# A change to a kernel

A Trainium2 kernel in raw Bass. Each change is traced through the code before it is run; then its result is given, and at the end why.

## The inputs

From the reference program:

~~~python
kernel_name = 'mk_seq_postln_d2_jaxref_r8_37ae21'
~~~

The reference program's inputs, by name, type and shape:

~~~text
L0_attn_x: float32 [4, 1024, 128]
L0_attn_t: float32 [512, 128]
L0_ffn_w_shared_in: float32 [128, 256]
L0_ffn_w_shared_out: float32 [128, 128]
L0_ffn_w1_shared: float32 [128, 256]
L0_ffn_w2: float32 [8, 128, 128]
L0_ffn_w_gate: float32 [128, 8]
L0_ffn_gate_bias: float32 [8]
L1_attn_phazor: float32 [128, 2]
L1_attn_phazor_init: float32 [128, 2]
L1_attn_last_conv_re: float32 [128]
L1_attn_last_conv_im: float32 [128]
L1_ffn_w_shared_in: float32 [128, 256]
L1_ffn_w_shared_out: float32 [128, 128]
L1_ffn_w1_shared: float32 [128, 256]
L1_ffn_w2: float32 [8, 128, 128]
L1_ffn_w_gate: float32 [128, 8]
L1_ffn_gate_bias: float32 [8]
~~~

## The kernel

This version passes the check below. Parts that the changes do not touch are left out, as marked.

~~~python
import itertools
import numpy as np
import concourse.bass as bass
from concourse import mybir
from contextlib import ExitStack
F32 = mybir.dt.float32
ALU = mybir.AluOpType
ACT = mybir.ActivationFunctionType
AX = mybir.AxisListType
ADD, SUB, MUL = ALU.add, ALU.subtract, ALU.mult
P = 128
BATCH, TIME = 4, 1024
TAPS = 512
CHUNKS = TIME // P
WIDE = BATCH * P
HALF = WIDE // 2
GROUP = 512
TILES = GROUP // P
EXPERTS = 8
HALF_EXPERTS = EXPERTS // 2
EPS = 1e-5
# ... lines 22 to 25 left out
ROOT_P = float(1.0 / np.sqrt(P))
GROUPS = 2 * BATCH
UNITS = 2 * GROUPS
ROUTES = 2 * BATCH
NT = 2 * TILES
LAST = UNITS - 1
PARTS = 2
PART_AT = [0, TILES - 1, TILES]
LOGITS = NT * EXPERTS
STRIP = 32
STRIPS = P // STRIP
STRIP_TOKENS = NT * P // STRIPS
DOUBLINGS = 10
# ... lines 39 to 69 left out
FWD_PARTS = [(0, 4), (4, 8), (8, LOADED)]
FWD_SLOT = {3: (0, 1, 1, 14), 1: (2, 3, 3, 15), 5: (4, 5, 5, 16), 2: (6, 17, 7, 18), 4: (8, 19, 9, 20), 0: (10, 11, 12, 13)}
INV_SLOT = {3: (0, 1, 14, 0), 1: (2, 3, 3, 15), 5: (4, 5, 5, 16), 2: (6, 7, 17, 18), 4: (8, 9, 19, 20), 0: (10, 11, 12, 13)}
def loaded(matrices, slots):
    m = np.zeros((P, LOADED, P), np.float32)
    for k, four in slots.items():
        for which, slot in enumerate(four):
# ... lines 77 to 79 left out
def in_parts(rows, parts):
    return np.concatenate([rows[:, lo:hi].reshape(-1) for lo, hi in parts])
def constants():
    return {
        "fwd": in_parts(loaded(forward_matrices(), FWD_SLOT), FWD_PARTS),
        "inv": loaded(inverse_matrices(), INV_SLOT),
        "ident": np.eye(P, dtype=np.float32),
# ... lines 87 to 93 stand in the diff
U_READY = {1: "v1", 5: "v5", 3: "v3", 2: "v20", 4: "v40", 0: "v41"}
ROUTES_OF = [(0, 1), (2,), (3,), (4,), (5,), (6,), (7,)]
ROUTE_OF = {batch: r for r, batches in enumerate(ROUTES_OF) for batch in batches}
# ... lines 97 to 99 left out
X_ORDER = [0, 2, 6, 4, 1, 5, 7, 3]
X_PARTS = [(0, 4), (4, 7), (7, 8)]
T_ORDER = [0, 1, 3, 2]
T_READY = {1: "V1", 5: "V5", 3: "V3", 2: "re2", 4: "re4", 0: "k6"}
# ... lines 104 to 113 stand in the diff
def ln1_piece(k):
    return k if k < 2 else k // 2 + 1
TURNS = [[(turn[0], int(turn[1])) for turn in turns] for turns in (
# ... lines 117 to 138 left out
def build(nc, d, out):
    ctx = ExitStack()
    with ctx:
        def sb(name, shape, dt=F32):
            return ctx.enter_context(nc.sbuf_tensor(name, shape, dt))
        def sem(name):
            return ctx.enter_context(nc.semaphore(name))
        xy = sb("xy", [P, 2, CHUNKS, HALF])
        def y_at(batch, first, count):
            return xy[:, batch // 2, first:first + count, batch % 2 * P:(batch % 2 + 1) * P]
        def y_chunk(batch, chunk):
            return xy[:, batch // 2, chunk, batch % 2 * P:(batch % 2 + 1) * P]
        def home(n, first=0, count=TILES):
            return y_at(n % GROUPS // 2, n % 2 * TILES + first, count)
# ... lines 153 to 156 left out
            return [ap[:, i * size:(i + 1) * size] for i in range(n)]
        def tile_at(half, at, other=None):
            area = (first, second)[half][:, 0:10240].rearrange("p (i c) -> p i c", c=HALF)
# ... lines 160 to 167 stand in the diff
        spec = [[[f[28 + 2 * k + i] for i in range(2)] for k in range(BLOCKS)] for f in flat]
        prod = [[second[:, 10240 + (2 * r + i) * GROUP:10240 + (2 * r + i + 1) * GROUP] for i in range(2)] for r in range(2)]
        fwd = third[:, 0:3072].rearrange("p (n c) -> p n c", c=P)
        inv = third[:, 3072:6144].rearrange("p (n c) -> p n c", c=P)
        filt = third[:, 6144:8704].rearrange("p (n c) -> p n c", c=P)
        t_in = filt[:, 0:4]
        t_w = filt[:, 4:8]
        t_u = filt[:, 8:20].rearrange("p (k i) c -> p k i c", k=BLOCKS)
        t_spec = sb("t_spec", [P, 4 + 3 * (BLOCKS - 1), P])
        wbc = [first[:, i * 4096:(i + 1) * 4096].rearrange("p (e c) -> p e c", e=EXPERTS) for i in range(2)]
# ... lines 178 to 182 left out
        zT = blocks(second[:, 11264:12288], 2, GROUP)
        hs_more = sb("hs_more", [P, 2 * GROUP])
        hs = (blocks(third[:, 0:3072], 6, GROUP) + blocks(third[:, 6144:8704], 5, GROUP) + blocks(hs_more[:], 2, GROUP)
# ... lines 186 to 192 stand in the diff
        w_gate = [sb(f"w_gate{l}", [P, STRIP]) for l in range(2)]
        bias = [sb(f"bias{l}", [P, 1]) for l in range(2)]
        logit_rows = sb("logit_rows", [P, STRIP_TOKENS])
        w_mean = [sb(f"w_mean{l}", [P, 1 + EXPERTS]) for l in range(2)]
        xT = [sb(f"xT{k}", [P, GROUP]) for k in range(GROUPS)]
        shifted, expo, key, pick = (sb(n, [P, 2 * NT, EXPERTS]) for n in ("shifted", "expo", "key", "pick"))
        gate = sb("gate", [P, 4, EXPERTS, TILES])
        gateT = [sb(f"gateT{i}", [4 * EXPERTS * TILES, P]) for i in range(2)]
        peak, total, rtotal, top, peak2, top2 = (sb(n, [P, 2 * NT]) for n in ("peak", "total", "rtotal", "top", "peak2", "top2"))
        junk = [xT[4 + e // 3][:, e % 3 * P:(e % 3 + 1) * P] for e in range(1 + EXPERTS)]
        ssq, ve, rs = ([sb(f"{n}{i}", [P, TILES]) for i in range(2)] for n in ("ssq", "ve", "rs"))
        nm3, ssq3, ve3, rs3, sh3 = ([sb(f"{n}{i}", [P, TILES]) for i in range(2)]
# ... lines 205 to 209 left out
        half_neg, half_pos = sb("half_neg", [P, NT]), sb("half_pos", [P, 1])
# ... lines 211 to 217 left out
        factor = [xT[GROUPS - 2][:], xT[GROUPS - 1][:]]
        def table_tmp(j):
            return xT[4][:, 0:1 << j], xT[5][:, 0:1 << j]
        ps = [ctx.enter_context(nc.psum_tensor(f"ps{i}", [P, GROUP], F32)) for i in range(8)]
        def block_bank(half, kind, i):
            return ps[BANKS[half][TURNS[half].index((kind, i))]]
        t_ps = [ps[4], ps[5]]
# ... lines 225 to 230 stand in the diff
        r_turned = [ps[2][:, 0:2 * P] if r == 1 else route_ps[:, 2 * P:4 * P] for r in range(ROUTES)]
        def r_logit(r):
            return r_turned[r].rearrange("p (h j s) -> p j h s", h=2, j=STRIPS)[:, :, :, 0:EXPERTS]
        r_key, r_rest = route_ps[:, 0:2 * LOGITS], route_ps[:, 2 * LOGITS:4 * LOGITS]
        r_gateT = route_ps[:, 4 * LOGITS:4 * LOGITS + P]
        gates = nc.dram_tensor("gates", (ROUTES, 2 * EXPERTS * TILES, P), F32).ap()
        x_loaded = [[sem(f"x_loaded{h}_{n}") for n in range(len(X_PARTS))] for h in range(2)]
        t_loaded, param_loaded = sem("t_loaded"), sem("param_loaded")
        fwd_loaded = [sem(f"fwd_loaded{i}") for i in range(3)]
        fwd_made, inv_made = sem("fwd_made"), sem("inv_made")
        inv_loaded, const_loaded = sem("inv_loaded"), sem("const_loaded")
        weights_loaded = [sem(f"weights_loaded{l}") for l in range(2)]
        set_up, padded, rows_set = sem("set_up"), sem("padded"), sem("rows_set")
        tab_sums, factored = sem("tab_sums"), sem("factored")
        dve_t, fwd_step = sem("dve_t"), [sem(f"fwd_step{h}") for h in range(2)]
        unity_made, sums_done, sums_kept = sem("unity_made"), sem("sums_done"), sem("sums_kept")
        t_block, x_block, t_kept = sem("t_block"), sem("x_block"), sem("t_kept")
        products, spectra, z_block, z_kept = sem("products"), sem("spectra"), sem("z_block"), sem("z_kept")
        dve_inv, pool_inv = [sem(f"dve_inv{h}") for h in range(2)], sem("pool_inv")
        inv_scaled = sem("inv_scaled")
        pool_col, pool_tab, act_tab = sem("pool_col"), sem("pool_tab"), sem("act_tab")
        dve_ln1, pool_ln1 = sem("dve_ln1"), sem("pool_ln1")
        normed1 = [sem(f"normed1_{k}") for k in range(GROUPS)]
        mean_found, centred = sem("mean_found"), sem("centred")
        ch_ready, ch_copied = sem("ch_ready"), sem("ch_copied")
        logits_done, logits_kept, logits_turned = sem("logits_done"), sem("logits_kept"), sem("logits_turned")
# ... lines 257 to 268 stand in the diff
        def load_x(engine, half, part):
# ... lines 270 to 276 stand in the diff
        def load_fwd(engine, part):
            lo, hi = FWD_PARTS[part]
            source = d["fwd"][P * P * lo:P * P * hi].rearrange("(p n c) -> p n c", p=P, c=P)
            engine.dma_start(fwd[:, lo:hi], source).then_inc(fwd_loaded[part], 16)
# ... lines 281 to 289 left out
        def _(sp):
            sp.dma_start(t_in, d["L0_attn_t"]).then_inc(t_loaded, 16)
# ... lines 292 to 299 left out
            sp.dma_start(ident[:], d["ident"]).then_inc(const_loaded, 16)
            sp.dma_start(rank[:], d["rank"]).then_inc(const_loaded, 16)
            for l in range(2):
                name = f"L{l}_ffn_"
                sp.dma_start(w_sin[l][:], d[name + "w_shared_in"]).then_inc(weights_loaded[l], 16)
                sp.dma_start(w_rin[l][:], d[name + "w1_shared"]).then_inc(weights_loaded[l], 16)
                sp.dma_start(w_out[l][:, 0], d[name + "w_shared_out"]).then_inc(weights_loaded[l], 16)
                sp.dma_start(w_out[l][:, 1:], d[name + "w2"].rearrange("e h c -> h e c")).then_inc(weights_loaded[l], 16)
                sp.wait_ge(padded, 4)
                sp.dma_start(w_gate[l][:, 0:EXPERTS], d[name + "w_gate"]).then_inc(weights_loaded[l], 16)
                for j in range(STRIPS):
                    sp.dma_start(bias[l][STRIP * j:STRIP * j + EXPERTS],
                                 d[name + "gate_bias"].rearrange("(p o) -> p o", o=1)).then_inc(weights_loaded[l], 16)
            def write_gates(r):
                sp.wait_ge(gate_copied, r + 1)
# ... lines 315 to 326 stand in the diff
                    sp.wait_ge(gate_written[ROUTE_OF[r] % 2], 16 * (ROUTE_OF[r] // 2 + 1))
                if n >= 2:
                    sp.wait_ge(scaled, EXPERTS * (n - 2) + HALF_EXPERTS)
                spread_part(n, r, g, 0)
                if n >= 2:
                    sp.wait_ge(scaled, EXPERTS * (n - 1))
                spread_part(n, r, g, 1)
            def store(n):
                sp.wait_ge(normed, n + 1)
                b, g = (n - GROUPS) // 2, n % 2
                sp.dma_start(out_dram[:, b, g], home(n)).then_inc(stored, 16)
# ... lines 338 to 341 left out
            for n in range(UNITS):
# ... lines 343 to 345 left out
                while spread < min(n + 4, written):
                    spread_gates(spread)
                    spread += 1
# ... lines 349 to 354 stand in the diff
        def _(pe):
            mm = nc.tensor.matmul
            def filter_block(i):
                k = ORDER[i]
                pe.wait_ge(dve_t, after(T_DVE, T_READY[k]))
                if i >= 2:
                    pe.wait_ge(t_kept, 2 * (i - 1))
                for o in range(2):
                    for q in range(2):
                        if k == 0:
                            last_ = mm(t_ps[i % 2][:, (2 * o + q) * P:(2 * o + q + 1) * P], fwd[:, FWD_SLOT[0][2 * q + o], :],
                                       t_u[:, 0, q, :], start=True, stop=True)
                        else:
                            last_ = mm(t_ps[i % 2][:, o * P:(o + 1) * P], fwd[:, FWD_SLOT[k][2 * o + q], :], t_u[:, k, q, :],
                                       start=(q == 0), stop=(q == 1))
                last_.then_inc(t_block, 1)
# ... lines 371 to 383 left out
            def transform_block(half, kind, i, between=None, pieces=1):
                k, turn = ORDER[i], TURNS[half].index((kind, i))
                bank_free(half, turn)
                if kind == "f":
                    if half and k in SUMMED:
                        pe.wait_ge(sums_kept, SUMMED.index(k) + 1)
                    else:
                        pe.wait_ge(fwd_step[half], after(FWD1, "v01") if half and k == 0 else after(FWD, U_READY[k]))
                    matrices, slots, source, done = fwd, FWD_SLOT[k], u[half][k], x_block
                else:
                    if k:
                        pe.wait_ge(spectra, spectra_after(half, i))
                    else:
                        pe.wait_ge(products, 2 * (6 * half + i + 1))
                    matrices, slots, source, done = inv, INV_SLOT[k], spec[half][k], z_block
                for o in range(2):
                    target = block_bank(half, kind, i)[:, o * HALF:(o + 1) * HALF]
                    if k == 0 and kind == "f":
                        last_ = mm(target, matrices[:, slots[2 * o], :], source[o], start=True, stop=True)
                        continue
                    for piece, q in itertools.product(range(pieces), range(2)):
                        at = slice(piece * HALF // pieces, (piece + 1) * HALF // pieces)
                        rows = prod[i % 2][q][:, o * HALF:(o + 1) * HALF] if k == 0 else source[q]
                        last_ = mm(target[:, at], matrices[:, slots[2 * o + q], :], rows[:, at], start=(q == 0), stop=(q == 1))
                    if o == 0 and between:
                        between()
                last_.then_inc(done, 1)
# ... lines 411 to 418 stand in the diff
                last_.then_inc(sums_done, 1)
            def channels(norm, k):
                turn = CH_TURN[(norm, k)]
                if norm == 1:
                    pe.wait_ge(normed1[k], 1)
                elif norm == 2:
                    pe.wait_ge(normed, k + 1)
                else:
                    pe.wait_ge(normed3, k + 1)
                if turn:
                    pe.wait_ge(ch_copied, turn)
                for t in range(TILES):
                    last_ = nc.tensor.transpose(to_ch[:, t * P:(t + 1) * P], home(k, t, 1).rearrange("p t c -> p (t c)"), ident[:])
                last_.then_inc(ch_ready, 1)
            def tokens3(m):
# ... lines 434 to 436 left out
                for t in range(TILES):
                    last_ = nc.tensor.transpose(to_tok3[:, t * P:(t + 1) * P], zT[m % 2][:, t * P:(t + 1) * P], ident[:])
                last_.then_inc(z_ready, 1)
            def logits(r):
# ... lines 441 to 446 left out
                for j in range(STRIPS):
                    x = xT[2 * (r % BATCH) + j // 2]
                    last_ = mm(r_strips[STRIP * j:STRIP * (j + 1)], w_gate[l][:],
                               x[:, j % 2 * STRIP_TOKENS:(j % 2 + 1) * STRIP_TOKENS], start=True, stop=True)
                last_.then_inc(logits_done, 1)
            def turn_logits(r):
# ... lines 453 to 455 left out
                for h in range(2):
                    last_ = nc.tensor.transpose(r_turned[r][:, h * P:(h + 1) * P], logit_rows[:, h * P:(h + 1) * P], ident[:])
                last_.then_inc(logits_turned, 1)
            def turn_gates(r):
                rows = len(ROUTES_OF[r]) * NT * EXPERTS
# ... lines 461 to 463 left out
            def project(n, target, weights):
                pieces = TILES if n == 0 else 1
                for piece in range(pieces):
                    at = slice(piece * GROUP // pieces, (piece + 1) * GROUP // pieces)
                    last_ = mm(target[:, at], weights, xT[n % GROUPS][:, at], start=True, stop=True)
# ... lines 469 to 505 left out
            def tile_rows(target, n, t):
                l, at = n // GROUPS, slice(t * P, (t + 1) * P)
                mm(target[:, at], h_shared[n % 2][:, at], w_out[l][:, 0], start=True, stop=False)
                for e in range(EXPERTS):
                    if t == 0:
                        pe.wait_ge(scaled, EXPERTS * n + e + 1)
                    last_ = mm(target[:, at], hs[(EXPERTS * n + e) % 16][:, at], w_out[l][:, 1 + e], start=False,
                               stop=(e == EXPERTS - 1))
                return last_
            def experts(n, between):
# ... lines 516 to 524 left out
                for t in range(TILES):
                    last_ = tile_rows(y_ps[n % 2], n, t)
# ... lines 527 to 530 left out
            def last_experts():
# ... lines 532 to 534 left out
                for part in range(PARTS):
                    for t in range(PART_AT[part], PART_AT[part + 1]):
                        last_ = tile_rows(last_y[part], LAST, t)
                    last_.then_inc(y_ready, 1)
            def slot(n):
# ... lines 540 to 571 left out
                if n == LAST:
# ... lines 573 to 575 left out
            def keep_running(count):
                for _ in range(count):
                    mm(to_ch[:, 0:P], idle_rows, idle_rows, start=True, stop=True)
            pe.wait_ge(rows_set, 1)
            keep_running(14)
            pe.wait_ge(fwd_made, 1)
# ... lines 582 to 589 stand in the diff
            transform_block(0, "f", 2)
            pe.wait_ge(fwd_made, 6)
            filter_block(4)
            filter_block(5)
            transform_block(0, "f", 3)
            transform_block(0, "f", 4)
            transform_block(0, "f", 5)
            pe.wait_ge(inv_made, 4)
            transform_block(0, "i", 0, pieces=2)
            for i in range(1, BLOCKS):
                transform_block(0, "i", i)
            transform_block(1, "f", 0)
            transform_block(1, "f", 1)
# ... lines 603 to 614 stand in the diff
            def second_turns():
                channels(1, 2)
                logits(0)
                channels(1, 3)
            transform_block(1, "f", 4, second_turns)
            turn_logits(0)
            logits(1)
            transform_block(1, "i", 0, lambda: turn_logits(1))
            transform_block(1, "i", 1)
            transform_block(1, "i", 2)
            transform_block(1, "f", 5)
            transform_block(1, "i", 3, lambda: turn_gates(0))
# ... lines 627 to 635 left out
        def _(act):
# ... lines 637 to 669 left out
            def scale_differences():
                act.wait_ge(dve_inv[1], after(INV, "rm"))
                rows = tile_at(1, INV_AT["rm"], INV_AT["sm"])
# ... lines 673 to 688 left out
            def normalise1(k):
                b, g = k // 2, k % 2
                act.wait_ge(pool_ln1, (ln1_piece(k) + 1) * 2)
                for t in range(TILES):
                    chunk = g * TILES + t
                    last_ = run(y_chunk(b, chunk), y_chunk(b, chunk), ACT.Identity,
                                bias=sh1[:, b, chunk:chunk + 1], scale=rs1[:, b, chunk:chunk + 1])
                last_.then_inc(normed1[k], 1)
            def copy_channels(norm, k):
                turn = CH_TURN[(norm, k)]
                act.wait_ge(ch_ready, turn + 1)
                if norm == 2:
                    if k >= 4:
                        act.wait_ge(driven, 2 * (k - 3))
                    target = x2T[k % 4]
                else:
# ... lines 705 to 708 left out
                    target = xT[k][:]
# ... lines 710 to 720 left out
            def exponentials(r):
                count = len(ROUTES_OF[r])
                act.wait_ge(dve_gate, gate_steps(r) + 2 * count)
                run(expo[:, 0:count * NT], shifted[:, 0:count * NT], ACT.Exp).then_inc(exp_done, 1)
            def copy_gates(r):
# ... lines 726 to 728 left out
                rows = len(ROUTES_OF[r]) * NT * EXPERTS
                run(gateT[r % 2][0:rows], r_gateT[0:rows], ACT.Copy).then_inc(gate_copied, 1)
            def tile(n, t):
                return home(n, t, 1).rearrange("p t c -> p (t c)")
            def squares(n):
                act.wait_ge(summed, n + 1)
                if n >= 2:
                    act.wait_ge(pool_ve, n - 1)
                for t in range(TILES):
                    last_ = run(tile(n, t), y_ps[n % 2][:, t * P:(t + 1) * P], ACT.Square, scale=ROOT_P,
                                accum_out=ssq[n % 2][:, t:t + 1])
                last_.then_inc(squared, 1)
            def normalise(n):
                act.wait_ge(pool_rs, n + 1)
# ... lines 743 to 760 stand in the diff
                if m >= 2:
                    act.wait_ge(pool_rs3, 2 * (m - 1))
                for t in range(TILES):
                    run(tile(m, t), to_tok3[:, t * P:(t + 1) * P], ACT.Copy, scale=-1.0 / P,
                        accum_out=nm3[m % 2][:, t:t + 1]).then_inc(meant3, 1)
            def squares3(m):
                for t in range(TILES):
                    act.wait_ge(meant3, m * TILES + t + 1)
                    last_ = run(tile(m, t), to_tok3[:, t * P:(t + 1) * P], ACT.Square, bias=nm3[m % 2][:, t:t + 1],
                                accum_out=ssq3[m % 2][:, t:t + 1])
                last_.then_inc(squared3, 1)
            def normalise3(m):
                act.wait_ge(pool_rs3, 2 * (m + 1))
                for t in range(TILES):
                    last_ = run(tile(m, t), to_tok3[:, t * P:(t + 1) * P], ACT.Identity,
                                bias=sh3[m % 2][:, t:t + 1], scale=rs3[m % 2][:, t:t + 1])
                last_.then_inc(normed3, 1)
# ... lines 778 to 857 left out
            keep_filter(3)
            make_forward(2)
            keep_filter(4)
# ... lines 861 to 868 stand in the diff
            centre_weights(1)
            keep_sums(2)
            normalise1(0)
# ... lines 872 to 896 left out
            halve_sums()
            silu(1, 1)
            table_products(7)
# ... lines 900 to 910 stand in the diff
            tt, ts_ = nc.gpsimd.tensor_tensor, nc.gpsimd.tensor_scalar
            for l in range(2):
                nc.gpsimd.memset(w_gate[l][:], 0.0).then_inc(padded, 1)
                nc.gpsimd.memset(bias[l][:], 0.0).then_inc(padded, 1)
            nc.gpsimd.memset(half_neg[:], -0.5).then_inc(set_up, 1)
            nc.gpsimd.memset(eps[:], EPS).then_inc(set_up, 1)
            nc.gpsimd.memset(half_pos[:], 0.5).then_inc(set_up, 1)
            nc.gpsimd.memset(euler[:], float(np.e)).then_inc(set_up, 1)
# ... lines 919 to 944 left out
            def small_table(j):
                tmp = table_tmp(j)
                n, re, im = 1 << j, zr[:, j:j + 1], zi[:, j:j + 1]
                done = 2 + 4 * (DOUBLINGS - 1) + 6 * j
# ... lines 949 to 986 left out
                def at(name, other=None):
                    return tile_at(1, INV_AT[name], other and INV_AT[other])
# ... lines 989 to 1012 left out
            def scale_shift1(piece):
                b, first_, count = LN1_PIECES[piece]
                at = slice(first_, first_ + count)
                pool.wait_ge(dve_ln1, ln1_steps(piece + 1))
                tt(rs1[:, b, at], ve1[:, b, at], half_neg[:, 0:count], ALU.pow).then_inc(pool_ln1, 1)
                pool.wait_ge(pool_ln1, piece * 2 + 1)
                tt(sh1[:, b, at], nm1[:, b, at], rs1[:, b, at], MUL).then_inc(pool_ln1, 1)
            def root(n):
                pool.wait_ge(squared, n + 1)
                tt(ve[n % 2][:], ssq[n % 2][:], eps[:, 0:TILES], ADD).then_inc(pool_ve, 1)
                pool.wait_ge(pool_ve, n + 1)
# ... lines 1024 to 1037 stand in the diff
                pool.wait_ge(pool_ve3, m + 1)
                if m >= 2:
                    pool.wait_ge(normed3, m - 1)
                tt(rs3[m % 2][:], ve3[m % 2][:], half_neg[:, 0:TILES], ALU.pow).then_inc(pool_rs3, 1)
                pool.wait_ge(pool_rs3, 2 * m + 1)
                tt(sh3[m % 2][:], nm3[m % 2][:], rs3[m % 2][:], MUL).then_inc(pool_rs3, 1)
            def drive_state(m):
                lo, hi = m % 2 * GROUP, (m % 2 + 1) * GROUP
# ... lines 1046 to 1050 left out
                tt(drive[0][m % 2], x2T[m % 4], in_re[:, lo:hi], MUL).then_inc(driven, 1)
                tt(drive[1][m % 2], x2T[m % 4], in_im[:, lo:hi], MUL).then_inc(driven, 1)
            def turn_state(m):
                lo, hi = m % 2 * GROUP, (m % 2 + 1) * GROUP
# ... lines 1055 to 1107 left out
            inverse_sums(3)
            table_sums(8)
            inverse_sums(4)
# ... lines 1111 to 1118 stand in the diff
            def filter_sums(piece):
                t = t_in
                A, C, Em, Ep = (t_w[:, i, :] for i in range(4))
                U = t_u
                t0, t1, t2, t3 = (t[:, T_ORDER.index(n), :] for n in range(4))
                if piece == 0:
                    dve.wait_ge(t_loaded, 16)
                    ts_(t0[0:1, :], t0[0:1, :], 1.0, None, ADD).then_inc(dve_t, 1)
                    dve.wait_ge(dve_t, after(T_DVE, "delta"))
                    tt(U[:, 3, 0, :], t0, t2, SUB).then_inc(dve_t, 1)
                    tt(U[:, 3, 1, :], t1, t3, SUB).then_inc(dve_t, 1)
                if piece == 1:
                    stt(A, t2, 0.5, t0, MUL, ADD).then_inc(dve_t, 1)
                    stt(C, t1, 0.5, t3, MUL, ADD).then_inc(dve_t, 1)
                    dve.wait_ge(dve_t, after(T_DVE, "C"))
                    stt(U[:, 1], t[:, 1:4:2], ROOT, t_w[:, 0:2], MUL, ADD).then_inc(dve_t, 1)
                    stt(U[:, 5], t[:, 1:4:2], -ROOT, t_w[:, 0:2], MUL, ADD).then_inc(dve_t, 1)
                if piece == 2:
                    tt(filt[:, 6:18:11], t[:, 0:2], t[:, 2:4], SUB).then_inc(dve_t, 1)
                    tt(filt[:, 7:14:6], t[:, 0:2], t[:, 2:4], ADD).then_inc(dve_t, 1)
                    dve.wait_ge(dve_t, after(T_DVE, "Ep"))
                    stt(U[:, 2, 0, :], U[:, 4, 1, :], 0.5, Em, MUL, ADD).then_inc(dve_t, 1)
                    stt(U[:, 4, 0, :], U[:, 2, 1, :], -0.5, Ep, MUL, ADD).then_inc(dve_t, 1)
                    tt(U[:, 0, 0, :], Ep, U[:, 2, 1, :], ADD).then_inc(dve_t, 1)
                    tt(U[:, 0, 1, :], Em, U[:, 4, 1, :], SUB).then_inc(dve_t, 1)
            def forward_transform(half, piece):
                step = fwd_step[half]
                x = {n: xy[:, half, i] for i, n in enumerate(X_ORDER)}
                def have(part):
                    dve.wait_ge(x_loaded[half][part], 16)
# ... lines 1149 to 1155 stand in the diff
                    return tile.unsqueeze(1).to_broadcast([P, 2, HALF])
                low, high = xy[:, half, 0:2], xy[:, half, 2:4]
                if piece == 0:
                    have(0)
                    tt(at("d06", "d24"), low, high, SUB).then_inc(step, 1)
                    tt(at("E", "D"), low, high, ADD).then_inc(step, 1)
                    have(1)
                    tt(at("s15"), x[1], x[5], ADD).then_inc(step, 1)
                    tt(at("d15"), x[1], x[5], SUB).then_inc(step, 1)
                    own("d15")
                    tt(at("H", "B"), at("s15", "d15"), twice(x[7]), SUB).then_inc(step, 1)
                    have(2)
                    own("H")
                    tt(rows(3, 0, (3, 1)), at("d06", "H"), at("d24", "x3"), SUB).then_inc(step, 1)
                if piece == 1:
                    stt(at("A", "C"), at("d24", "H"), 0.5, at("d06", "x3"), MUL, ADD).then_inc(step, 1)
# ... lines 1172 to 1181 stand in the diff
                    tt(rows(0, 1), at("Em"), at("Ep"), SUB).then_inc(step, 1)
                if piece == 2 and not half:
                    tt(at("F", "G"), at("s15", "d15"), twice(x[7]), ADD).then_inc(step, 1)
                    own("F")
                    tt(at("Fm", "Em"), at("F", "E"), at("D", "x3"), SUB).then_inc(step, 1)
                    tt(at("Fp", "Ep"), at("F", "E"), at("D", "x3"), ADD).then_inc(step, 1)
                if piece == 3:
                    own("Fp")
                    tt(rows(0, 0, (2, 1)), at("Ep", "G"), at("Fp", "d24"), ADD).then_inc(step, 1)
                    stt(rows(2), at("Fm"), 0.5, at("Em"), MUL, ADD).then_inc(step, 1)
                    tt(rows(0, 1, (4, 1)), at("Em", "G"), at("Fm", "d24"), SUB).then_inc(step, 1)
                    stt(rows(4), at("Fp"), -0.5, at("Ep"), MUL, ADD).then_inc(step, 1)
# ... lines 1194 to 1212 left out
                def at(name, other=None):
                    return tile_at(half, INV_AT[name], other and INV_AT[other])
# ... lines 1215 to 1255 left out
            def moments1(piece):
                b, first_, count = LN1_PIECES[piece]
                at, here = slice(first_, first_ + count), slice(b * NT + first_, b * NT + first_ + count)
                stats, sums = stats1[:, here], sums1[:, here]
                done = ln1_steps(piece)
# ... lines 1261 to 1278 left out
            def normalise_rows(k):
                b, g = k // 2, k % 2
                dve.wait_ge(pool_ln1, (ln1_piece(k) + 1) * 2)
                for t in range(TILES):
                    chunk = g * TILES + t
                    last_ = ts_(y_chunk(b, chunk), y_chunk(b, chunk), rs1[:, b, chunk:chunk + 1],
# ... lines 1285 to 1288 left out
            def route_first(r):
                batches = ROUTES_OF[r]
                done, count = gate_steps(r), len(batches) * NT
# ... lines 1292 to 1308 left out
                first_ = 2 * len(batches)
# ... lines 1310 to 1315 left out
            def route_second(r):
                batches = ROUTES_OF[r]
                done, count = gate_steps(r) + 2 * (len(batches) - 1), len(batches) * NT
# ... lines 1319 to 1350 left out
                tt(gate[:, 0:groups].rearrange("p g e t -> p g t e"), key_.rearrange("p (g t) e -> p g t e", t=TILES),
                   over_experts(all_(rtotal)).rearrange("p (g t) e -> p g t e", t=TILES), MUL).then_inc(dve_gate, 1)
            def hidden(n, kind):
                dve.wait_ge(up_done, 2 * n + kind + 1)
                dve.wait_ge(silu_done, 2 * n + kind + 1)
                if kind == 0:
                    target, up = h_shared[n % 2], shared_ps[:]
                else:
                    target = up = routed_ps(n)[:]
                tt(target, up, sil[kind], MUL).then_inc(h_done, 1)
            def scale_rows(n, between):
                dve.wait_ge(h_done, 2 * n + 2)
                rows = routed_ps(n)
                if n == 1:
# ... lines 1365 to 1372 stand in the diff
            def tiles(ap):
                return ap.rearrange("p (t c) -> p t c", c=P)
# ... lines 1375 to 1385 stand in the diff
            def scan(m):
                lo, hi = m % 2 * GROUP, (m % 2 + 1) * GROUP
                dve.wait_ge(pool_col, 13)
                for part in range(2):
# ... lines 1390 to 1394 left out
                    start = state[part][:, lo - 1:lo] if m % 2 else col[:, 10 + part:11 + part]
                    nc.vector.tensor_tensor_scan(state[part][:, lo:hi], col[:, 6:7].to_broadcast([P, GROUP]),
# ... lines 1397 to 1455 left out
            scale_rows(0, {})
            hidden(1, 0)
            hidden(1, 1)
# ... lines 1459 to 1466 stand in the diff
PARAMS = ["L1_attn_phazor", "L1_attn_phazor_init", "L1_attn_last_conv_re", "L1_attn_last_conv_im"]
def laid_out(name, value):
    if name == "L0_attn_x":
        x = value.reshape(2, 2, CHUNKS, P, P).transpose(3, 0, 2, 1, 4)[:, :, X_ORDER]
        x = x.reshape(P, 2, CHUNKS, HALF)
        return np.concatenate([in_parts(x[:, half], X_PARTS) for half in range(2)])
# ... lines 1473 to 1489 left out
~~~

## The check

Each version is built for the chip and then run in the instruction-level simulator with its race detector on. The run must end, and the outputs must be finite and agree with the reference within bounds. A version can fail by a data race, a semaphore race, a deadlock, NaN or inf, wrong values, a read of memory that it has not written, or a refusal by the build. The simulator fills memory that was never written with NaN and refuses most reads of bytes that still belong to an earlier tile. The race detector takes semaphore waits and drains, with what follows from them, as order. Queue order serves between TensorE's matmuls and transposes, except in the row-tile case below; on another engine it does not order a compute instruction's write after an earlier compute instruction's read, whatever the distance. It also counts as data races, when nothing orders them, two engines on one PSUM bank and 32-partition quadrant, reads included; two matmuls from different row tiles of one tiling mode into one bank and quadrant; and two Pool instructions in which different Q7 cores both read or both write the same 16 partitions, the cores being counted from each operand's start partition. A wait on an engine's compute instruction covers its earlier compute instructions. Most reads of SBUF or PSUM bytes last written under another tensor's name are refused, padding included.

## Change 1, to the kernel above

~~~diff
--- before.py
+++ after.py
@@ -87,7 +87,7 @@
         "rank": np.tile(np.arange(EXPERTS, 0, -1, dtype=np.float32), (P, 1, 1)),
     }
 FWD = ["d06", "E", "s15", "d15", "H", "v3", "A", "v1", "v5", "F", "Fm", "Fp", "v21", "v20", "v41", "v40"]
-FWD1 = [*FWD[:FWD.index("v5") + 1], "F", "low", "high", "v00", "v01"]
+FWD1 = [*FWD[:FWD.index("v5") + 1], "F", "S", "low", "high", "v00", "v01"]
 T_DVE = ["delta", "re3", "V3", "A", "C", "V1", "V5", "Em", "Ep", "re2", "re4", "k0", "k6"]
 INV = ["a", "rm", "aR", "g", "p", "m", "um", "e", "o", "ep", "f", "y0", "s", "qr", "qm", "y1", "y4", "y5", "y7"]
 INV_SUMS = INV[INV.index("um") + 1:]
@@ -104,10 +104,7 @@
 def after(steps, name):
     return steps.index(name) + 1
 SUMMED = [2, 4]
-ROW_SUMS = {
-    2: ((("E", 1.0), ("s15", 0.5), ("x7", 0.5), ("D", -0.5), ("x3", -1.0)), (("d15", 1.0), ("x7", 1.0), ("d24", 1.0))),
-    4: ((("E", 1.0), ("x3", 1.0), ("s15", -0.5), ("x7", -0.5), ("D", -0.5)), (("d15", 1.0), ("x7", 1.0), ("d24", -1.0))),
-}
+ROW_SUMS = {2: ((("S", 1.0), ("T", -1.0)), (("G", 1.0), ("d24", 1.0))), 4: ((("S", 1.0), ("T", 1.0)), (("G", 1.0), ("d24", -1.0)))}
 LN1_PIECES = [(0, 0, TILES), (0, TILES, TILES), (1, 0, NT), (2, 0, NT), (3, 0, NT)]
 def ln1_steps(piece):
     return sum(count + 6 for _, _, count in LN1_PIECES[:piece])
@@ -160,8 +157,9 @@
             return area[:, at] if other is None else area[:, at:other + 1:other - at]
         flat = [blocks(a[:, 0:10240], 40, HALF) for a in (first, second)]
         u = [[[f[2 * k + i] for i in range(2)] for k in range(BLOCKS)] for f in flat]
-        FWD_AT = {name: 12 + i for i, name in enumerate((
-            "Fm", "Em", "Fp", "Ep", "s15", "d15", "d06", "d24", "H", "B", "F", "G", "E", "D", "A", "C", "x3"))}
+        FWD_AT = [{name: 12 + i for i, name in enumerate(names)} for names in (
+            ("Fm", "Em", "Fp", "Ep", "s15", "d15", "d06", "d24", "H", "B", "F", "G", "E", "D", "A", "C", "x3"),
+            ("S", "Em", "T", "Ep", "s15", "d15", "d06", "d24", "H", "B", "E", "D", "F", "G", "A", "C", "x3"))]
         INV_AT = {name: at for at, name in zip([*range(12, 28), *range(30, 40)], (
             "p", "uu", "m", "f", "q", "g", "r", "v", "a", "cc", "rm", "sm", "s", "qm", "gv", "qr",
             "aR", "t2", "w", "ep", "t1", "e", "o", "um", "ph", "mh"))}
@@ -186,7 +184,7 @@
               + [second[:, 7168:7680]] + blocks(second[:, 10240:11264], 2, GROUP))
         ident = sb("ident", [P, P])
         rank = sb("rank", [P, 1, EXPERTS])
-        UNITY = {1.0: ident[:], -1.0: filt[:, 0], 0.5: filt[:, 1], -0.5: filt[:, 2]}
+        UNITY = {1.0: ident[:], -1.0: filt[:, 0]}
         w_sin = [sb(f"w_sin{l}", [P, 2 * P]) for l in range(2)]
         w_rin = [sb(f"w_rin{l}", [P, 2 * P]) for l in range(2)]
         w_out = [sb(f"w_out{l}", [P, 1 + EXPERTS, P]) for l in range(2)]
@@ -225,6 +223,7 @@
         gate_ps, shared_ps, y_ps, to_tok3, to_ch, route_ps = ps[0], ps[1], [ps[3], ps[4]], ps[5], ps[6], ps[7]
         idle_rows = xT[GROUPS - 1][:, 0:P]
         last_y = [ps[4], ps[5]]
+        last_sum, last_square = xT[0][:, 0:P + 1], xT[1][:, 0:P + 1]
         def routed_ps(n):
             return to_tok3 if n == 1 else ps[2]
         r_strips = route_ps[:, 0:STRIP_TOKENS]
@@ -257,12 +256,14 @@
         dve_gate, exp_done = sem("dve_gate"), sem("exp_done")
         gate_turned, gate_copied = sem("gate_turned"), sem("gate_copied")
         gate_written = [sem(f"gate_written{i}") for i in range(2)]
+        first_spread = [sem(f"first_spread{pair}") for pair in range(EXPERTS // 2)]
         spread_done = [[sem(f"spread_done{i}_{part}") for part in range(2)] for i in range(2)]
         gate_done, up_done, silu_done, h_done = (sem(n) for n in ("gate_done", "up_done", "silu_done", "h_done"))
         scaled, y_ready, summed = sem("scaled"), sem("y_ready"), sem("summed")
         squared, pool_ve, pool_rs, normed = sem("squared"), sem("pool_ve"), sem("pool_rs"), sem("normed")
         driven, scanned, turned, subbed = sem("driven"), sem("scanned"), sem("turned"), sem("subbed")
         z_ready, z_added = sem("z_ready"), sem("z_added")
+        last_squared, last_normed = sem("last_squared"), sem("last_normed")
         meant3, squared3, pool_ve3, pool_rs3, normed3 = sem("meant3"), sem("squared3"), sem("pool_ve3"), sem("pool_rs3"), sem("normed3")
         stored = sem("stored")
         out_dram = out.rearrange("b (g n p) c -> p b g n c", p=P, g=2)
@@ -270,7 +271,7 @@
             lo, hi = X_PARTS[part]
             target = xy[:, half, lo:hi].rearrange("p n c -> p (n c)")
             if part == 2:
-                target = tile_at(half, FWD_AT["x3"])
+                target = tile_at(half, FWD_AT[half]["x3"])
             first_ = P * HALF * (half * CHUNKS + lo)
             source = d["L0_attn_x"][first_:first_ + P * HALF * (hi - lo)].rearrange("(p c) -> p c", p=P)
             engine.dma_start(target, source).then_inc(x_loaded[half][part], 16)
@@ -315,12 +316,17 @@
                 batches = ROUTES_OF[r]
                 target = gates[batches[0]:batches[-1] + 1].rearrange("r a c -> (r a) c")
                 sp.dma_start(target, gateT[r % 2][0:len(batches) * NT * EXPERTS]).then_inc(gate_written[r % 2], 16)
+            def spread_rows(n, r, g, first_, count, done):
+                first_row = (g * EXPERTS + first_) * TILES
+                rows = gates[r, first_row:first_row + count * TILES].rearrange("a c -> (a c)")
+                target = wbc[n % 2][:, first_:first_ + count]
+                sp.dma_start(target.rearrange("p e c -> p (e c)"), rows.partition_broadcast(P)).then_inc(done, 16)
             def spread_part(n, r, g, part):
-                first_row = (2 * g + part) * HALF_EXPERTS * TILES
-                rows = gates[r, first_row:first_row + HALF_EXPERTS * TILES].rearrange("a c -> (a c)")
-                target = wbc[n % 2][:, part * HALF_EXPERTS:(part + 1) * HALF_EXPERTS]
-                sp.dma_start(target.rearrange("p e c -> p (e c)"), rows.partition_broadcast(P)).then_inc(
-                    spread_done[n % 2][part], 16)
+                if n == 0:
+                    for pair in (2 * part, 2 * part + 1):
+                        spread_rows(n, r, g, 2 * pair, 2, first_spread[pair])
+                    return
+                spread_rows(n, r, g, part * HALF_EXPERTS, HALF_EXPERTS, spread_done[n % 2][part])
             def spread_gates(n):
                 r, g = n // 2, n % 2
                 if g == 0:
@@ -349,6 +355,7 @@
                 if n - 1 >= GROUPS:
                     store(n - 1)
             sp.wait_ge(normed, LAST + 1)
+            sp.wait_ge(last_normed, 1)
             sp.dma_start(out_dram[:, BATCH - 1, 1, 0:PART_AT[1]], home(LAST, 0, PART_AT[1])).then_inc(stored, 16)
             sp.wait_ge(stored, 16 * (GROUPS - 1 + PARTS))
         @block.tensor
@@ -411,8 +418,7 @@
             def add_rows(k, between=None):
                 for o, terms in enumerate(ROW_SUMS[k]):
                     for n, (name, factor_) in enumerate(terms):
-                        rows = xy[:, 1, X_ORDER.index(7)] if name == "x7" else tile_at(1, FWD_AT[name])
-                        last_ = mm(ps[SUMMED.index(k)][:, o * HALF:(o + 1) * HALF], UNITY[factor_], rows,
+                        last_ = mm(ps[SUMMED.index(k)][:, o * HALF:(o + 1) * HALF], UNITY[factor_], tile_at(1, FWD_AT[1][name]),
                                    start=(n == 0), stop=(n == len(terms) - 1))
                         if o == 1 and n == 0 and between:
                             between()
@@ -582,8 +588,9 @@
             filter_block(0)
             filter_block(1)
             keep_running(6)
+            pe.wait_ge(fwd_made, 2)
+            filter_block(2)
             pe.wait_ge(fwd_made, 4)
-            filter_block(2)
             filter_block(3)
             transform_block(0, "f", 0)
             transform_block(0, "f", 1)
@@ -603,12 +610,12 @@
             transform_block(1, "f", 2)
             pe.wait_ge(const_loaded, 16 * 2)
             pe.wait_ge(weights_loaded[0], 16 * (5 + STRIPS))
-            pe.wait_ge(unity_made, 3)
+            pe.wait_ge(unity_made, 1)
             pe.wait_ge(z_kept, 12)
-            pe.wait_ge(fwd_step[1], after(FWD, "A"))
+            pe.wait_ge(fwd_step[1], after(FWD1, "S"))
             add_rows(2)
-            add_rows(4, lambda: channels(1, 0))
-            transform_block(1, "f", 3)
+            add_rows(4)
+            transform_block(1, "f", 3, lambda: channels(1, 0))
             shared_gate(0)
             channels(1, 1)
             shared_up(0)
@@ -743,18 +750,17 @@
                 for t in range(TILES):
                     last_ = run(tile(n, t), y_ps[n % 2][:, t * P:(t + 1) * P], ACT.Copy, scale=rs[n % 2][:, t:t + 1])
                 last_.then_inc(normed, 1)
-            def last_squares(part):
-                act.wait_ge(summed, LAST + part + 1)
-                if part == 0:
-                    act.wait_ge(pool_ve, LAST - 1)
-                for t in range(PART_AT[part], PART_AT[part + 1]):
-                    last_ = run(tile(LAST, t), last_y[part][:, t * P:(t + 1) * P], ACT.Square, scale=ROOT_P,
+            def last_squares():
+                act.wait_ge(summed, LAST + 2)
+                act.wait_ge(pool_ve, LAST - 1)
+                for t in range(PART_AT[1]):
+                    last_ = run(tile(LAST, t), last_y[0][:, t * P:(t + 1) * P], ACT.Square, scale=ROOT_P,
                                 accum_out=ssq[LAST % 2][:, t:t + 1])
                 last_.then_inc(squared, 1)
-            def last_normalise(part):
-                act.wait_ge(pool_rs, LAST + part + 1)
-                for t in range(PART_AT[part], PART_AT[part + 1]):
-                    last_ = run(tile(LAST, t), last_y[part][:, t * P:(t + 1) * P], ACT.Copy, scale=rs[LAST % 2][:, t:t + 1])
+            def last_normalise():
+                act.wait_ge(pool_rs, LAST + 1)
+                for t in range(PART_AT[1] - 1):
+                    last_ = run(tile(LAST, t), last_y[0][:, t * P:(t + 1) * P], ACT.Copy, scale=rs[LAST % 2][:, t:t + 1])
                 last_.then_inc(normed, 1)
             def means3(m):
                 act.wait_ge(z_added, m + 1)
@@ -861,8 +867,7 @@
             keep_filter(5)
             make_inverse()
             act.wait_ge(const_loaded, 16 * 2)
-            for scale in (-1.0, 0.5, -0.5):
-                run(UNITY[scale], ident[:], ACT.Copy, scale=scale).then_inc(unity_made, 1)
+            run(UNITY[-1.0], ident[:], ACT.Copy, scale=-1.0).then_inc(unity_made, 1)
             centre_weights(0)
             for i in range(BLOCKS):
                 keep_inverse(0, i)
@@ -900,11 +905,9 @@
             table_products(8)
             for n in range(UNITS):
                 slot(n)
-            for part in range(PARTS):
-                last_squares(part)
-            for part in range(PARTS):
-                last_normalise(part)
-            act.wait_ge(normed, LAST + PARTS)
+            last_squares()
+            last_normalise()
+            act.wait_ge(last_normed, 2)
             act.dma_start(out_dram[:, BATCH - 1, 1, PART_AT[1]:TILES], home(LAST, PART_AT[1], TILES - PART_AT[1])).then_inc(stored, 16)
         @block.gpsimd
         def _(pool):
@@ -1024,14 +1027,16 @@
                 if n >= 2:
                     pool.wait_ge(normed, n - 1)
                 tt(rs[n % 2][:], ve[n % 2][:], half_neg[:, 0:TILES], ALU.pow).then_inc(pool_rs, 1)
-            def last_root(part):
-                at = slice(PART_AT[part], PART_AT[part + 1])
-                pool.wait_ge(squared, LAST + part + 1)
+            def last_roots():
+                at = slice(0, PART_AT[1])
+                pool.wait_ge(squared, LAST + 1)
                 tt(ve[LAST % 2][:, at], ssq[LAST % 2][:, at], eps[:, at], ADD).then_inc(pool_ve, 1)
-                pool.wait_ge(pool_ve, LAST + part + 1)
-                if part == 0:
-                    pool.wait_ge(normed, LAST - 1)
+                pool.wait_ge(pool_ve, LAST + 1)
+                pool.wait_ge(normed, LAST - 1)
                 tt(rs[LAST % 2][:, at], ve[LAST % 2][:, at], half_neg[:, at], ALU.pow).then_inc(pool_rs, 1)
+                at = slice(PART_AT[1], TILES)
+                pool.wait_ge(last_squared, 1)
+                tt(rs[LAST % 2][:, at], ssq[LAST % 2][:, at], half_neg[:, at], ALU.pow).then_inc(pool_rs, 1)
             def root3(m):
                 pool.wait_ge(squared3, m + 1)
                 ts_(ve3[m % 2][:], ssq3[m % 2][:], 1.0 / P, EPS, MUL, ADD).then_inc(pool_ve3, 1)
@@ -1111,8 +1116,7 @@
             first_state()
             for n in range(UNITS):
                 slot(n)
-            for part in range(PARTS):
-                last_root(part)
+            last_roots()
         @block.vector
         def _(dve):
             tt, ts_, stt = nc.vector.tensor_tensor, nc.vector.tensor_scalar, nc.vector.scalar_tensor_tensor
@@ -1149,7 +1153,7 @@
                 def own(name):
                     dve.wait_ge(step, after(FWD, name))
                 def at(name, other=None):
-                    return tile_at(half, FWD_AT[name], other and FWD_AT[other])
+                    return tile_at(half, FWD_AT[half][name], other and FWD_AT[half][other])
                 def rows(k, i=0, other=None):
                     return tile_at(half, 2 * k + i, other and 2 * other[0] + other[1])
                 def twice(tile):
@@ -1172,10 +1176,12 @@
                     own("A")
                     stt(rows(1, 0, (1, 1)), at("B", "D"), ROOT, at("A", "C"), MUL, ADD).then_inc(step, 1)
                     stt(rows(5, 0, (5, 1)), at("B", "D"), -ROOT, at("A", "C"), MUL, ADD).then_inc(step, 1)
+                if piece == 1 and half:
+                    tt(at("F", "G"), at("s15", "d15"), twice(x[7]), ADD).then_inc(step, 1)
+                    dve.wait_ge(step, after(FWD1, "F"))
+                    stt(at("S", "T"), at("D", "F"), -0.5, at("E", "x3"), MUL, ADD).then_inc(step, 1)
                 if piece == 2 and half:
-                    tt(at("F"), at("s15"), x[7], ADD).then_inc(step, 1)
                     tt(at("Em"), at("E"), at("D"), ADD).then_inc(step, 1)
-                    dve.wait_ge(step, after(FWD1, "F"))
                     tt(at("Ep"), at("F"), at("x3"), ADD).then_inc(step, 1)
                     dve.wait_ge(step, after(FWD1, "high"))
                     tt(rows(0), at("Em"), at("Ep"), ADD).then_inc(step, 1)
@@ -1365,8 +1371,10 @@
                     dve.wait_ge(spectra, spectra_after(1, BLOCKS - 2))
                     dve.wait_ge(z_kept, 24)
                 for e in range(EXPERTS):
-                    if e % HALF_EXPERTS == 0:
-                        dve.wait_ge(spread_done[n % 2][e // HALF_EXPERTS], 16 * (n // 2 + 1))
+                    if n == 0 and e % 2 == 0:
+                        dve.wait_ge(first_spread[e // 2], 16)
+                    if n and e % HALF_EXPERTS == 0:
+                        dve.wait_ge(spread_done[n % 2][e // HALF_EXPERTS], 16 * (n // 2 + n % 2))
                     tt(hs[(EXPERTS * n + e) % 16], rows[:], wbc[n % 2][:, e], MUL).then_inc(scaled, 1)
                     if e in between:
                         between[e]()
@@ -1375,11 +1383,25 @@
             def add_input(n):
                 dve.wait_ge(y_ready, n + 1)
                 tt(tiles(y_ps[n % 2][:]), tiles(y_ps[n % 2][:]), home(n), ADD).then_inc(summed, 1)
-            def last_input(part):
-                lo, hi = PART_AT[part], PART_AT[part + 1]
-                y = tiles(last_y[part][:])[:, lo:hi]
-                dve.wait_ge(y_ready, LAST + part + 1)
-                tt(y, y, home(LAST, lo, hi - lo), ADD).then_inc(summed, 1)
+            def last_tile(t):
+                return home(LAST, t, 1).rearrange("p t c -> p (t c)")
+            def last_inputs():
+                y = tiles(last_y[0][:])[:, 0:PART_AT[1]]
+                nc.vector.memset(last_sum[:, P:P + 1], float(np.sqrt(P * EPS))).then_inc(summed, 1)
+                dve.wait_ge(y_ready, LAST + 1)
+                tt(y, y, home(LAST, 0, PART_AT[1]), ADD).then_inc(summed, 1)
+                t = PART_AT[1]
+                dve.wait_ge(y_ready, LAST + PARTS)
+                tt(last_sum[:, 0:P], last_y[1][:, t * P:(t + 1) * P], last_tile(t), ADD).then_inc(summed, 1)
+                dve.wait_ge(summed, LAST + 3)
+                dve.wait_ge(pool_ve, LAST - 1)
+                stt(last_square, last_sum, 1.0 / P, last_sum, MUL, MUL, accum_out=ssq[LAST % 2][:, t:t + 1]).then_inc(last_squared, 1)
+            def last_rows():
+                t = PART_AT[1]
+                dve.wait_ge(pool_rs, LAST + 1)
+                ts_(last_tile(t - 1), last_y[0][:, (t - 1) * P:t * P], rs[LAST % 2][:, t - 1:t], None, MUL).then_inc(last_normed, 1)
+                dve.wait_ge(pool_rs, LAST + 2)
+                ts_(last_tile(t), last_sum[:, 0:P], rs[LAST % 2][:, t:t + 1], None, MUL).then_inc(last_normed, 1)
             def add_tokens(m):
                 dve.wait_ge(z_ready, m + 1)
                 tt(tiles(to_tok3[:]), tiles(to_tok3[:]), home(m), ADD).then_inc(z_added, 1)
@@ -1459,8 +1481,8 @@
             scale_rows(1, {})
             for n in range(UNITS):
                 slot(n)
-            for part in range(PARTS):
-                last_input(part)
+            last_inputs()
+            last_rows()
 INPUTS = ["L0_attn_x", "L0_attn_t", "L0_ffn_w_shared_in", "L0_ffn_w_shared_out", "L0_ffn_w1_shared", "L0_ffn_w2",
           "L0_ffn_w_gate", "L0_ffn_gate_bias", "L1_ffn_w_shared_in", "L1_ffn_w_shared_out", "L1_ffn_w1_shared", "L1_ffn_w2",
           "L1_ffn_w_gate", "L1_ffn_gate_bias"]
~~~

### Trace

1. Diff hunks in order.
 - `FWD1` gains "S" after "F". `ROW_SUMS` now uses S, T, G, d24.
 - `FWD_AT` becomes per half. `UNITY` keeps only 1.0 and -1.0.
 - New views `last_sum` and `last_square` sit in xT[0] and xT[1], 129 columns each.
 - New semaphores: `first_spread[4]`, `last_squared`, `last_normed`.
 - `load_x` follows `FWD_AT[half]`. Unit 0's gate spread goes in four pairs.
 - SP adds a wait on `last_normed`. `add_rows` changes its operands, and `filter_block(2)` moves ahead of the `fwd_made` 4 wait.
 - `unity_made` drops to 1, and `channels(1, 0)` moves into `transform_block(1, "f", 3)`.
 - The final unit's squares and scaling are split between ACT and DVE, with the roots in `last_roots`.
 - DVE forward piece 1 makes F, G, S, T for half 1. `scale_rows` waits are rewritten.

2. Do the half-1 forward sums keep their values? New slots are S12, Em13, T14, Ep15, E22, D23, F24, G25, x3 28.
 - `at("D", "F")` is 23,24 and `at("E", "x3")` is 22,28, so S = E - 0.5D and T = x3 - 0.5F, with F = s15 + x7.
 - S - T = E + 0.5 s15 + 0.5 x7 - 0.5D - x3, the old row for k=2. S + T gives the old row for k=4. G = d15 + x7 replaces two terms.
 - The other pairs stay ascending: `at("d24", "x3")` is 19,28 and `at("d06", "x3")` is 18,28.
 The values agree.

3. Do the step counts match? Through v5 there are 9 increments, then F=10, S=11, low=12, high=13, v00=14, v01=15. The code issues F/G, S/T, Em, Ep in that order. The stt waits for 10 before reading F, and Ep reads F after that same wait. PE waits for 11, which covers G, S and T. Em and Ep write slots 13 and 15, apart from S and T, so PE's reads are not overwritten by them.

4. Unit 0 spread: pairs 0 and 1 come from part 0, pairs 2 and 3 from part 1, each with its own semaphore reaching 16. DVE waits for 16 at e = 0, 2, 4, 6. The rows start at (8g + 2·pair)·4 and cover 2·4 rows, matching `wbc[0][:, 2·pair:2·pair+2]`. For `spread_done`, n=1 waits 16·(0+1)=16 and n=3 waits 32. Set 0 no longer counts unit 0, so n=2 waits 16·1=16 and n=4 waits 32; both counts are right.

5. Is `filter_block(2)` early? It is k=5, slots 4, 5, 16. Which increment of `fwd_made` stands for slot 16 is in left-out lines, so this stays undecided. `unity_made` now has one increment and one wait of 1, and only -1.0 and 1.0 are looked up in `ROW_SUMS`. `channels(1, 0)` still issues before `shared_gate(0)`, `channels(1, 1)` and `logits(0)`.

6. The final unit: LAST=15, `PART_AT` = [0, 3, 4]. With 15 earlier units, `summed` stands at 15. The memset makes 16, the ps[4] add 17, the `last_sum` add 18. ACT waits `LAST + 2` = 17, so it starts after the ps[4] add. The stt waits for 18, so it sees both the 128 sums and the column holding sqrt(P·EPS). Its accumulator is sum(x²)/128 + EPS, and Pool raises that to -0.5 directly. Is the old content of ssq[1] still needed? `pool_ve` ≥ 14 closes that, since `root(13)` makes its add the 14th.

7. Is xT[0] free for the memset? Its last named PE users are unit 8's `project` and the logits of route 4. DVE has by then passed `hidden(15)`, whose `up_done` wait covers earlier PE instructions. xT[1] is covered the same way.

8. Roots: `pool_ve` reaches 16 and `pool_rs` 16, then `pool_rs` 17 after `last_squared` ≥ 1. The write of rs[1] follows `normed` ≥ 14, when unit 13's scaling has read it. No cycle appears: the DVE `last_rows` needs Pool, Pool needs ACT `squared` 16 and DVE `last_squared`, and DVE issues that before `last_rows`.

9. During squares, ACT reads ps[4] while DVE reads `last_y[1]`, which is ps[5]; the banks differ. Does that separation hold in the scaling stage?
 - ACT: `act.wait_ge(pool_rs, LAST + 1)`, then for t = 0, 1 `run(tile(LAST, t), last_y[0][:, t * P:(t + 1) * P], ...)`, reading ps[4] columns 0:256.
 - DVE: `dve.wait_ge(pool_rs, LAST + 1)`, then `ts_(last_tile(t - 1), last_y[0][:, (t - 1) * P:t * P], ...)` with t=3, reading ps[4] columns 256:384.
 - Both are released by the same value, 16. Both cover all 128 partitions, hence all four quadrants of bank ps[4].

10. Is there another edge between them? ACT's next increment is `normed` 16, which only SP waits on. DVE's next is `last_normed`, which ACT waits on only after both its reads. DVE has no wait on `normed`, and ACT none on `last_normed` before `last_normalise`. The DVE work before its wait ends with the stt, which does not touch ps[4]. Nothing orders the pair. Disjoint columns do not help: the Trainium skill's PSUM page says ScalarE and VectorE must be kept apart by bank and quadrant, reads against reads included, and that a collision mostly returns wrong data.

11. The removed code had ACT scale every tile of both parts, so this DVE read of ps[4] is new. The remaining stores are ordered: SP waits `normed` 16 and `last_normed` 1 for tiles 0 to 2, and ACT waits `last_normed` 2 for tile 3. `stored` still totals 16·9.

12. The arithmetic and the printed counts hold. The one open place is slot 16's increment, in unseen lines. The unordered ACT and DVE reads of ps[4] exist on every schedule, since neither engine waits for the other. The forecast is a data race reported as a PSUM bank conflict in the last unit's scaling.

Verdict before the run: it fails with a data race (chance of passing: 4 in 100).

### Result

The version failed with a data race.

~~~text
PsumBankConflict: PSUM bank conflict (core 0): Activation READ(ps4) and the earlier DVE READ(ps4) both use PSUM bank 4, partitions 0-31, and nothing orders them: the earlier instruction is DVE instruction #479 and engine Activation is only synchronized with DVE instructions through #476.
Prior Instruction I-3621 : DVE TensorScalarPtr wait:S[pool_rs]>=16 out=[dt.float32@xy_set+3712:[[4096, 128], [1, 128]]] in=[dt.float32@ps4_set+256:[[512, 128], [1, 128]], dt.float32@rs1_set+2:[[4, 128], [1, 1]]] op0=AluOpType.mult reverse0=False op1=AluOpType.bypass reverse1=False apply_transpose=False is_tensor_scalar_addr=False is_scalar_tensor_tensor=False is_tensor_tensor_scan=False negate_second_output=False  update:S[last_normed]++1
Current Instruction I-2323 : ACT Activation wait:S[pool_rs]>=16 out=[dt.float32@xy_set+3200:[[4096, 128], [1, 128]]] in=[dt.float32@ps4_set:[[512, 128], [1, 128]], 0, dt.float32@rs1_set:[[4, 128], [1, 1]], 0] func=ActivationFunctionType.Copy 
~~~

## Trying a fix

Steps 9 and 10 found this: DVE #479 (I-3621) is the `last_rows` read at `ps4_set+256`; ACT I-2323 is the scaling read at `ps4_set`. Both wait only for `pool_rs` 16. DVE needs ACT's `normed` 16 first; no other printed final-unit pair lacks such an edge.

~~~diff
--- before.py
+++ after.py
@@ -1400,4 +1400,5 @@
                 t = PART_AT[1]
                 dve.wait_ge(pool_rs, LAST + 1)
+                dve.wait_ge(normed, LAST + 1)
                 ts_(last_tile(t - 1), last_y[0][:, (t - 1) * P:t * P], rs[LAST % 2][:, t - 1:t], None, MUL).then_inc(last_normed, 1)
                 dve.wait_ge(pool_rs, LAST + 2)
~~~

Fifteen earlier units bring `normed` to 15, and ACT's second final read makes it 16, so DVE enters ps4 only after both ACT reads. ACT needs only `pool_rs` 16 for that increment and waits for `last_normed` afterwards, so no cycle forms. Counts for the stores are unchanged. The remaining risk is a wrong value or race that the earlier stop hid in tile 3 or the stores; passing is likely. Chance of passing: 92 in 100.

The patched version passed the check.

The run confirms the added wait and the final outputs; the patched version was not run on a chip. That `normed` stands at 15 before the final unit rests on the calls in the left-out `slot` bodies, with which the printed waits for `normed` agree. The patch cures the fault but gives up the overlap with ACT's two scalings: tile 2 must follow them, and tile 3, which reads only SBUF, is held back too. The cause's "DVE needs ACT's `normed` 16 first" is too narrow: ACT waiting for `last_normed` 1 would order the reads as well.

## Why change 1 failed

The deciding rule is stated in the check: two engines on one PSUM bank and quadrant need an order, reads included. Before the change, one engine scaled all the tiles, and `summed` put the DVE adds ahead of ACT's reads, so no scaling read of ACT met one of DVE.

The Trainium skill's PSUM page says that reads of one bank and quadrant by two engines at once raise `PSUM_COLLISION`. The unpatched kernel could meet that error, and wrong data, on a chip whenever the two reads overlap, which the shared release allows; it was not run there.

The trace in hindsight. Steps 9 and 10 decided it, and they hold. The recount holds too: `summed` 16, 17, 18; `pool_rs` 16 then 17; FWD1 S = 11 and v01 = 15; `stored` 16·9 = 144.

Step 5 left slot 16's `fwd_made` increment open and took k=5 from an unprinted `ORDER`. The patched version keeps that early `filter_block(2)`, so the check accepts it. Step 7 leaned on the left-out `slot` bodies for who last used xT[0]; the patched version keeps that reuse too.

To carry over. When a change splits the work on a PSUM tile between two engines, list every access each engine makes to the same bank and 32-partition quadrant, and require an order between each such pair, by semaphore waits, drains or what follows from them, even if both only read disjoint columns.
